# A change to a kernel

A Trainium2 kernel in raw Bass. Each change is traced through the code before it is run; then its result is given, and at the end why.

## The inputs

From the reference program:

~~~python
kernel_name = 'mk_conv_preact_d2_conv_nhwc256_r4_dc814e'
~~~

The reference program's inputs, by name, type and shape:

~~~text
x: float32 [32, 32, 32, 64]
L0_conv_q: float32 [2, 16]
L0_conv_Wk: float32 [64, 32]
L0_conv_Wv: float32 [64, 32]
L0_conv_Wmlp: float32 [32, 4]
L0_conv_alpha: float32 []
L0_conv_We: float32 [4, 3, 3, 64, 64]
L0_conv_be: float32 [4, 64]
L1_conv_t_in_w: float32 [256, 64]
L1_conv_t_conv_w: float32 [128, 4]
L1_conv_t_conv_b: float32 [128]
L1_conv_t_xproj_w: float32 [36, 128]
L1_conv_t_dt_w: float32 [128, 4]
L1_conv_t_dt_b: float32 [128]
L1_conv_t_A_log: float32 [128, 16]
L1_conv_t_D: float32 [128]
L1_conv_t_out_w: float32 [64, 128]
L1_conv_d_in_w: float32 [256, 64]
L1_conv_d_conv_w: float32 [128, 4]
L1_conv_d_conv_b: float32 [128]
L1_conv_d_xproj_w: float32 [36, 128]
L1_conv_d_dt_w: float32 [128, 4]
L1_conv_d_dt_b: float32 [128]
L1_conv_d_A_log: float32 [128, 16]
L1_conv_d_D: float32 [128]
L1_conv_d_out_w: float32 [64, 128]
~~~

## The kernel

This version passes the check below. Parts that the changes do not touch are left out, as marked.

~~~python
from contextlib import ExitStack
import concourse.bass as bass
from concourse import mybir
IMAGES, SIDE, CH = 32, 32, 64
HEADS, DIM_HEAD, EXPERTS, STEPS = 2, 16, 4, 3
PIX = SIDE * SIDE // 2
ROWS2 = SIDE // 2
INNER, STATES, TAPS = 128, 16, 4
SEQS = PIX // SIDE
UNITS = IMAGES * 4
MAIN, ANTI = 3 * 128, 3 * 64
PHASES = 2 * STEPS
PAD = TAPS - 1
WIDE = SIDE + PAD
def build(nc, x_in, wk, q, wvT, wmlp, alpha, we, be, mamba_w, out, mid_x, mid_n):
# ... lines 16 to 19 left out
    def sb(name, shape, dt=f32):
        return ctx.enter_context(nc.sbuf_tensor(name, shape, dt))
    def sem(name):
        return ctx.enter_context(nc.semaphore(name))
    with ctx:
# ... lines 25 to 83 left out
        with ExitStack() as setup_ctx:
# ... lines 85 to 111 left out
            def _(dve):
# ... lines 113 to 149 left out
                nc.vector.tensor_tensor(wk_sb[:], wk_sb[:], q_sb[:], ALU.mult).then_inc(dve_chain, 1)
# ... lines 151 to 153 left out
                for par in range(2):
                    rows = slice(64 * par, 64 * par + 64)
                    for n in range(HEADS):
                        at = 8 * par + 4 * n
# ... lines 158 to 165 left out
                for par in range(2):
                    rows = slice(64 * par, 64 * par + 64)
                    for n in range(HEADS):
                        at = 64 + 8 * par + 4 * n
# ... lines 170 to 205 left out
def stage1(nc, x_in, mid_x, norm_rows, c):
# ... lines 207 to 209 left out
    TEAM = 4
# ... lines 211 to 215 left out
    with ctx:
        def sb(name, shape, dt=f32):
            return ctx.enter_context(nc.sbuf_tensor(name, shape, dt))
        def sem(name):
            return ctx.enter_context(nc.semaphore(name))
        team, two = range(TEAM), range(2)
# ... lines 222 to 253 left out
        allowed = [sb(f"allowed_{g}", [128, TEAM, EXPERTS]) for g in two]
        penalty = [sb(f"penalty_{g}", [128, TEAM, EXPERTS]) for g in two]
        p_route = ctx.enter_context(nc.psum_tensor("p_route", [128, 512], f32))
        p_conv = [ctx.enter_context(nc.psum_tensor(f"p_conv{n}", [128, 512], f32)) for n in range(3)]
        p_modul = [ctx.enter_context(nc.psum_tensor(f"p_modul{b}", [128, 512], f32)) for b in two]
# ... lines 259 to 262 left out
        fresh_in = [sem(f"s1_fresh{g}") for g in two]
        x_loaded = [sem(f"s1_x_loaded{g}") for g in two]
        stored = [sem(f"s1_stored{g}") for g in two]
# ... lines 266 to 301 left out
        def ge(eng, s, value):
            if not isinstance(value, int) or value > 0:
                eng.wait_ge(s, value)
        def each_phase(eng, slot):
            for k in range(PHASES - 1):
                slot(0, k, False, True)
            with eng.Fori(0, BODIES - 1) as i:
                slot(i, PHASES - 1, True, True)
                for k in range(PHASES - 1):
                    slot(i + 1, k, True, True)
            slot(BODIES - 1, PHASES - 1, True, False)
        def norm_in_phase(i, k, before, after):
            if k == PHASES - 1:
                return (4 * i + 2, "in", 0) if after else None
            if k == 0:
                return (4 * i - 1 if before else 1, "in", 1)
            if k in (1, 2) and before:
                return (4 * i - 1 + k, "out", k - 1)
            return None
        def conv_taken(eng, i, k, a):
            if k < PHASES - 2:
                ge(eng, x_step, 16 * i + (4 * k + a + 1))
            else:
                ge(eng, x1_ready, 8 * i + (4 * (k - PHASES + 2) + a + 1))
        @block.sync
        def _(sp):
# ... lines 328 to 339 left out
            def turn(body):
                for g in two:
# ... lines 342 to 344 left out
            for g in two:
                fetch_fresh(0, g)
            sp.wait_ge(zeroed, ZEROS)
            for g in two:
                fetch(0, g)
            for g in two:
                sp.wait_ge(x_norm, g + 1)
                fetch_fresh(1, g)
            with sp.Fori(0, BODIES - 2) as i:
                for g in two:
# ... lines 355 to 358 left out
            for g in two:
                store(BODIES - 1, g)
            for g in two:
                sp.wait_ge(stored[g], 32 * TEAM * BODIES)
        @block.tensor
        def _(pe):
# ... lines 365 to 372 left out
            def score(i, k, a):
                g, t = k % 2, k // 2
                P = i * PHASES + k
                if a == 0:
                    ge(pe, parts_ready, P)
# ... lines 378 to 393 left out
            def modulation(P, a):
                pe.wait_ge(mod_w_ready, P + 1)
                ge(pe, padded_ready, 4 * P + a - 1)
                nc.tensor.matmul(p_modul[a % 2][:], mod_w[:, a, :], attn[:], start=True, stop=True).then_inc(modul_done, 1)
            def conv_main(i, k, a):
# ... lines 399 to 404 left out
                elif k:
                    conv_taken(pe, i, k - 1, a + 1)
                elif not isinstance(i, int) or i:
                    conv_taken(pe, i - 1, PHASES - 1, a + 1)
                for dx in range(3):
                    nc.tensor.matmul(bank[:], w_mixed[g][a][:, 0, dx, :], padded[g][a][:, :, dx:dx + SIDE],
                                     start=(dx == 0), stop=False)
            def conv_anti(i, k, a):
# ... lines 413 to 415 left out
                for dx in range(3):
                    mm = nc.tensor.matmul(bank[:], w_mixed[g][a][:, 1, dx, :], shifted[g][a][:, :, dx:dx + SIDE],
                                          start=False, stop=(dx == 2))
                mm.then_inc(conv_done, 1)
            def slot(i, k, before, after):
                norm = norm_in_phase(i, k, before, after)
                P = i * PHASES + k
                last = (i, k - 1) if k else (i - 1, PHASES - 1)
                runs_conv = k > 0 or before
                if runs_conv:
                    conv_main(*last, 0)
                score(i, k, TEAM - 1)
                swap(P)
                if norm:
                    group_mean(norm[0])
                if runs_conv:
                    conv_anti(*last, 0)
                total(P)
                if norm:
                    group_var(norm[0])
                if runs_conv:
                    conv_main(*last, 1)
                logits(P)
                modulation(P, 0)
                modulation(P, 1)
                if runs_conv:
                    conv_anti(*last, 1)
                    conv_main(*last, 2)
                modulation(P, 2)
                if runs_conv:
                    conv_anti(*last, 2)
                modulation(P, 3)
                if runs_conv:
                    conv_main(*last, 3)
                    conv_anti(*last, 3)
                if after:
                    for a in range(TEAM - 1):
                        score(*((i, k + 1) if k < PHASES - 1 else (i + 1, 0)), a)
# ... lines 454 to 459 left out
            each_phase(pe, slot)
# ... lines 461 to 468 left out
        def _(act):
# ... lines 470 to 479 left out
            def scale_experts(P, a):
                ge(act, w_ready, 4 * P + a - 1)
                b = a % 2
                nc.scalar.mul(mix0[b][:], c["we"][:, 0, :], wsel[:, a, 0:1]).then_inc(scaled, 1)
            def shift(P, g, a):
                ge(act, conv_done, 4 * (P - 2) + a + 1)
# ... lines 486 to 490 left out
            def slot(i, k, before, after):
                P, g = i * PHASES + k, k % 2
                norm = norm_in_phase(i, k, before, after)
                steps = 1 <= k <= PHASES - 2
                act.wait_ge(neg_top_ready, P + 1)
                ge(act, modul_done, 4 * P)
                nc.scalar.activation(attn[:], p_route[0:R, :], ACT.Exp, bias=neg_top[:],
                                     accum_out=parts[0:R, 1:2]).then_inc(exp_done, 1)
                if steps:
                    step_out(i, k - 1, 0)
                act.wait_ge(wexp_in, P + 1)
                nc.scalar.activation(prob[:], logit[:], ACT.Exp, scale=1.0 / 1.5).then_inc(wexp_done, 1)
                if norm:
                    group_root(norm[0])
                if steps:
                    step_out(i, k - 1, 1)
                act.wait_ge(wsel_ready, P + 1)
                scale_experts(P, 0)
                scale_experts(P, 1)
                if steps:
                    step_out(i, k - 1, 2)
                shift(P, g, 0)
                scale_experts(P, 2)
                shift(P, g, 1)
                if steps:
                    step_out(i, k - 1, 3)
                scale_experts(P, 3)
                shift(P, g, 2)
                shift(P, g, 3)
            group_root(0)
            act.wait_ge(zeroed, ZEROS)
            each_phase(act, slot)
# ... lines 523 to 525 left out
        def _(pool):
            for g in two:
                for a in team:
                    nc.gpsimd.memset(padded[g][a][:, :, 0:1], 0.0).then_inc(zeroed, 1)
                    nc.gpsimd.memset(padded[g][a][:, :, SIDE + 1:], 0.0).then_inc(zeroed, 1)
                    nc.gpsimd.memset(xn[g][a][:, :, 0:PAD], 0.0).then_inc(zeroed, 1)
        @block.vector
        def _(dve):
# ... lines 534 to 551 left out
            def norm_variance_in(n):
# ... lines 553 to 555 left out
                chain(nc.vector.tensor_tensor(gn[:, 2, :], gn[:, 1, :], gn[:, 1, :], ALU.mult))
# ... lines 557 to 560 left out
            def norm_apply(n, src, dst, finish):
                dve.wait_ge(gn_rs, n + 1)
                for src_r, dst_r in ((5, 8), (8, 9)):
                    chain(nc.vector.tensor_tensor(gn[:, 6, :], gn[:, src_r, :], gn[:, src_r, :], ALU.mult))
                    chain(nc.vector.tensor_tensor(gn[:, 6, :], gn[:, 6, :], gn[:, 3, :], ALU.mult))
                    chain(nc.vector.tensor_scalar(gn[:, 6, :], gn[:, 6, :], -0.5, 1.5, ALU.mult, ALU.add))
                    chain(nc.vector.tensor_tensor(gn[:, dst_r, :], gn[:, 6, :], gn[:, src_r, :], ALU.mult))
                for a in team:
                    to = dst[a][:] if finish is x_norm else dst[a][:, :, PAD:]
                    x = src[a][:] if finish is x_norm else src[a][:].rearrange("p (j w) -> p j w", w=SIDE)
                    o = nc.vector.tensor_scalar(to, x, gn[:, 0, a:a + 1], gn[:, 9, a:a + 1],
                                                ALU.subtract, ALU.mult)
# ... lines 573 to 587 left out
            def slot(i, k, before, after):
                g, t = k % 2, k // 2
                P = i * PHASES + k
                if k == PHASES - 1 and not isinstance(i, int):
# ... lines 592 to 594 left out
                elif k == PHASES - 1:
                    assert n_links[0] == LINKS, n_links[0]
                    n_links[0], n_links[1] = 0, (BODIES - 1) * LINKS + loop_start[0]
                norm = norm_in_phase(i, k, before, after)
# ... lines 599 to 605 left out
                elif k == 0 and before:
# ... lines 607 to 620 left out
                nc.vector.scalar_tensor_tensor(neg_top[:], top[0:R, :], -1.0, p_small[0:R, P_SWAP],
                                               ALU.mult, ALU.min).then_inc(neg_top_ready, 1)
                if 1 <= k <= 2 * (STEPS - 1):
                    chain(nc.vector.scalar_tensor_tensor(allowed[1 - g][:, :, 0:3], rank[:, :, 0:3], 0.5,
                                                         allowed[1 - g][:, :, 0:3], ALU.is_gt, ALU.mult))
                    chain(nc.vector.tensor_scalar(penalty[1 - g][:], allowed[1 - g][:], -1.0, 1e9, ALU.add, ALU.mult))
# ... lines 627 to 629 left out
                nc.vector.tensor_tensor_reduce(
                    out=scrap[:], in0=p_route[64:64 + R, :], in1=attn[:], scale=1.0, scalar=0.0,
                    op0=ALU.mult, op1=ALU.add, accum_out=parts[0:R, 0:1]).then_inc(parts_ready, 1)
                dve.wait_ge(sum_done, P + 1)
                chain(nc.vector.reciprocal(r[:], p_small[0:R, P_SUM][:, 1:2]))
                chain(nc.vector.tensor_tensor(ratio[:], p_small[0:R, P_SUM][:, 0:1], r[:], ALU.mult))
                nc.vector.tensor_scalar(ratios[:], c["pick"][:].rearrange("p a e -> p (a e)"), ratio[:], None, ALU.mult).then_inc(ratios_ready, 1)
                chain(nc.vector.tensor_scalar(kmap[:], r[:], float(PIX), c["gain"][0:R, 3:4], ALU.mult, ALU.mult))
                ge(dve, modul_done, 4 * P)
                nc.vector.tensor_scalar(mod_w[:].rearrange("p a c -> p (a c)"),
                                        c["spread"][:].rearrange("p a c -> p (a c)"), kmap[:], None,
                                        ALU.mult).then_inc(mod_w_ready, 1)
                if norm:
                    norm_variance(number)
                def modulate(a):
                    dve.wait_ge(modul_done, 4 * P + a + 1)
                    ge(dve, conv_done, 4 * (P - 2) + a + 1)
                    nc.vector.scalar_tensor_tensor(padded[g][a][:, :, 1:SIDE + 1],
                                                   p_modul[a % 2][:].rearrange("p (j w) -> p j w", j=ROWS2), 1.0,
                                                   xc[g][a][:].rearrange("p (j w) -> p j w", j=ROWS2),
                                                   ALU.add, ALU.mult).then_inc(padded_ready, 1)
                dve.wait_ge(logit_done, P + 1)
                chain(nc.vector.tensor_tensor(logit[:], p_small[:, P_LOGIT].rearrange("p (a e) -> p a e", e=EXPERTS),
                                              allowed[g][:], ALU.mult))
                chain(nc.vector.tensor_tensor(logit[:], logit[:], penalty[g][:], ALU.add))
                chain(nc.vector.reduce_max(col[:, 0, :], logit[:], X))
                def per_image(j):
                    return col[:, j, :].unsqueeze(2).broadcast_to([128, TEAM, EXPERTS])
# ... lines 658 to 662 left out
                chain(nc.vector.tensor_tensor(prob[:], prob[:], per_image(2), ALU.mult))
                w_e = prob[:].unsqueeze(3).broadcast_to([128, TEAM, EXPERTS, EXPERTS])
                w_j = prob[:].unsqueeze(2).broadcast_to([128, TEAM, EXPERTS, EXPERTS])
                nc.vector.tensor_tensor(above[:], w_j, w_e, ALU.is_gt)
                chain(nc.vector.tensor_tensor(equal[:], w_j, w_e, ALU.is_equal))
                chain(nc.vector.tensor_tensor(equal[:], equal[:],
                                              c["tie"][:].unsqueeze(1).broadcast_to([128, TEAM, EXPERTS, EXPERTS]), ALU.mult))
                chain(nc.vector.tensor_tensor(above[:], above[:], equal[:], ALU.add))
                chain(nc.vector.reduce_sum(rank[:], above[:], X))
                chain(nc.vector.scalar_tensor_tensor(chosen[:], rank[:], 1.5, prob[:], ALU.is_lt, ALU.mult))
# ... lines 673 to 675 left out
                ge(dve, w_ready, 4 * P)
                nc.vector.tensor_tensor(wsel[:], chosen[:], per_image(5), ALU.mult).then_inc(wsel_ready, 1)
                modulate(1)
                dve.wait_ge(wsel_ready, P + 1)
                chain(nc.vector.tensor_tensor(bias_e[:], wsel[:],
                                              c["be"][:].unsqueeze(1).broadcast_to([128, TEAM, EXPERTS]), ALU.mult))
# ... lines 682 to 684 left out
                def mix_first(a):
                    dve.wait_ge(scaled, 4 * P + a + 1)
                    nc.vector.scalar_tensor_tensor(mix0[a % 2][:], c["we"][:, 1, :], wsel[:, a, 1:2], mix0[a % 2][:],
                                                   ALU.mult, ALU.add).then_inc(mix_ready, 1)
                def mix_second(a):
                    dve.wait_ge(mix_ready, 8 * P + (1, 2, 5, 6)[a])
                    nc.vector.scalar_tensor_tensor(mix0[a % 2][:], c["we"][:, 2, :], wsel[:, a, 2:3], mix0[a % 2][:],
                                                   ALU.mult, ALU.add).then_inc(mix_ready, 1)
                def mix_last(a):
                    dve.wait_ge(mix_ready, 8 * P + (3, 4, 7, 8)[a])
                    ge(dve, conv_done, 4 * (P - 2) + a + 1)
                    nc.vector.scalar_tensor_tensor(w_mixed[g][a][:].rearrange("p m d c -> p (m d c)"), c["we"][:, 3, :],
                                                   wsel[:, a, 3:4], mix0[a % 2][:], ALU.mult, ALU.add).then_inc(w_ready, 1)
# ... lines 698 to 716 left out
            for g in two:
# ... lines 718 to 722 left out
            each_phase(dve, slot)
# ... lines 724 to 728 left out
def stage2(nc, mid_x, norm_rows, out, c):
    f32, bf16 = mybir.dt.float32, mybir.dt.bfloat16
    ACT, ALU = mybir.ActivationFunctionType, mybir.AluOpType
    ident, wi_rows, wi_cols, w_rows, w_cols, d_diag, wcb, wbc, wdt, wdtb, wa, wo = (
        c[k] for k in ("ident", "wi_rows", "wi_cols", "w_rows", "w_cols", "d_diag", "wcb", "wbc", "wdt", "wdtb", "wa", "wo"))
    N = STATES
    HALF = SIDE // 2
    ROWS, COLS = 0, 1
    BODIES = IMAGES - 2
    TURN = 5
    DEEP = 8
    LAG = 5
    AHEAD = 4
    CHUNK = 2
# ... lines 743 to 754 stand in the diff
            return ctx.enter_context(nc.sbuf_tensor(name, shape, dt))
        def ps(name):
            return ctx.enter_context(nc.psum_tensor(name, [128, 512], f32))
        def sem(name):
            return ctx.enter_context(nc.semaphore(name))
        norm_in = [sb(f"norm_in{h}", [128, SEQS * WIDE]) for h in range(2)]
        resid = sb("resid", [128, PIX])
        rows_out = sb("rows_out", [128, SIDE, ROWS2])
        cols_in = sb("cols_in", [128, SIDE, ROWS2 + 2])
        result = sb("result", [128, ROWS2, SIDE])
        two, four = range(2), range(4)
        gate = [sb(f"gate{n}", [128, PIX]) for n in four]
        xconv = [sb(f"xconv{b}", [128, PIX]) for b in two]
        soft = sb("soft", [128, PIX])
# ... lines 769 to 775 stand in the diff
        bc_scratch = [nc.dram_tensor(f"bc_scratch{b}", (STATES, 2, PIX), f32, kind="Internal").ap() for b in two]
        pool_drive = [sb(f"pool_drive{b}", [128, 2, PIX]) for b in two]
        read = sb("read", [128, DEEP, PIX])
        gated = [sb(f"gated{b}", [128, PIX]) for b in two]
        p_a, p_b = ps("p_a"), ps("p_b")
        p_dtx = ps("p_dtx")
        p_drive = ctx.enter_context(nc.psum_tensor("p_drive", [128, 4, 512], f32))
        p_y = ps("p_y")
        norm_loaded = [sem(f"norm_loaded{h}") for h in two]
        resid_loaded = sem("resid_loaded")
        out_stored = sem("out_stored")
        conv_done = sem("conv_done")
# ... lines 788 to 800 left out
        bc_loaded = [sem(f"bc_loaded{k}") for k in range(CHUNKS)]
# ... lines 802 to 804 left out
        drive_moved = sem("drive_moved")
        decay_done = sem("decay_done")
        drive_done = sem("drive_done")
        scan_done = sem("scan_done")
        read_done = sem("read_done")
# ... lines 810 to 813 left out
        cols_ready = sem("cols_ready")
        decay_zeroed = sem("decay_zeroed")
        def ge(eng, s, value):
            if not isinstance(value, int) or value > 0:
                eng.wait_ge(s, value)
        def gate_of(unit):
            m, half, image = unit
            if m == ROWS:
                return half + 2 * image if isinstance(image, int) and image < 2 else half + 2
            return half + 2 * (image - IMAGES + 2) if isinstance(image, int) and image >= IMAGES - 2 else half
        def each_unit(eng, slot):
            first = [(ROWS, v % 2, v // 2) for v in range(4)]
# ... lines 826 to 842 stand in the diff
            def spread_bc(i, unit, b):
                def at(per, more):
                    return per * unit + more if i is None else 4 * per * i + (per * unit + more)
                sp.wait_ge(rows_copied, at(1, 1))
                for j in two:
                    if j:
                        ge(sp, read_done, at(PAIRS, 1 - PAIRS))
                    sp.dma_start(bc_scratch[b][:, j, :], bc_rows[b][STATES * j:STATES * j + STATES, :]).then_inc(rows_stored, 16)
                sp.wait_ge(rows_stored, at(32, 32))
                for k in range(CHUNKS):
                    if k:
                        ge(sp, read_done, at(PAIRS, k + 1 - PAIRS))
                    part = bc_scratch[b][CHUNK * k:CHUNK * k + CHUNK].rearrange("s j n -> (s j n)")
                    sp.dma_start(bc_all[:, CHUNK * k:CHUNK * k + CHUNK, :, :].rearrange("p s j n -> p (s j n)"),
                                 part.partition_broadcast(128)).then_inc(bc_loaded[k], 16)
            def fetch_norm(image, before):
                for h in two:
                    ge(sp, z_done, before + h)
# ... lines 861 to 863 left out
            def store(image):
                sp.wait_ge(left, 4 * image + 6 if not isinstance(image, int) or image < IMAGES - 1 else UNITS)
# ... lines 866 to 886 left out
            for n in range(BODIES - 1, IMAGES):
                for v in range(4 if n == BODIES - 1 else 3):
                    if n < IMAGES - 1:
                        spread_bc(None, 4 * n + 5 + v, (v + 1) % 2)
                    if v == 2:
                        store(n)
                        if n < IMAGES - 1:
                            fetch_resid(n + 1)
            sp.wait_ge(out_stored, 16 * IMAGES)
        @block.tensor
        def _(pe):
            def rows_of(half):
                return norm_in[half][:].rearrange("p (q t) -> p q t", t=WIDE)
            def project_conv(u, unit):
                m, half, image = unit
                if m == ROWS:
                    pe.wait_ge(norm_loaded[half], 32 * image + 32)
                else:
                    pe.wait_ge(cols_ready, image + 1)
                ge(pe, left, u - 2)
                ge(pe, rows_copied, u)
                if m == ROWS:
                    for pair in two:
                        mm = nc.tensor.matmul(p_a[:], w_rows[:, pair, :],
                                              rows_of(half)[:, :, PAD - 2 * pair:PAD - 2 * pair + SIDE],
                                              start=(pair == 0), stop=(pair == 1))
                else:
                    for p, terms in ((0, ((0, 0), (1, 1), (2, 2))), (1, ((3, 0), (4, 1)))):
                        for n, shift in terms:
                            mm = nc.tensor.matmul(p_a[:, 256 * p:256 * p + 256], w_cols[:, n, :],
                                                  cols_in[:, HALF * half:HALF * half + HALF, 2 - shift:2 - shift + ROWS2],
                                                  start=(shift == 0), stop=((n, shift) == terms[-1]))
                mm.then_inc(conv_done, 1)
            def project_z(u, unit):
                m, half, _ = unit
                ge(pe, dt_ready, u)
                if m == ROWS:
                    nc.tensor.matmul(p_b[:], wi_rows[0:CH, INNER:], rows_of(half)[0:CH, :, PAD:],
                                     start=True, stop=True).then_inc(z_done, 1)
                else:
                    for p in two:
                        mm = nc.tensor.matmul(p_b[:, 256 * p:256 * p + 256], wi_cols[p][:, INNER:],
                                              cols_in[:, HALF * half:HALF * half + HALF, 2:], start=True, stop=True)
                    mm.then_inc(z_done, 1)
            def project_bc(u, b, unit):
                m = unit[0]
                pe.wait_ge(xconv_ready, u + 1)
                nc.tensor.matmul(p_a[0:2 * N, :], wbc[m][:], xconv[b][:],
                                 start=True, stop=True).then_inc(bc_done, 1)
            def project_dt(u, b, unit):
                m = unit[0]
                pe.wait_ge(xconv_ready, u + 1)
                pe.wait_ge(gate_ready, u + 1)
                nc.tensor.matmul(p_b[:], wdt[m][:], xconv[b][:], start=True, stop=True).then_inc(dtraw_done, 1)
            def sum_dt(u):
                pe.wait_ge(relu_done, u + 1)
                nc.tensor.matmul(p_b[:], ident[:], relu[:], start=True, stop=False)
                pe.wait_ge(soft_steps, 3 * u + 3)
                nc.tensor.matmul(p_b[:], ident[:], soft[:], start=False, stop=True).then_inc(dt_summed, 1)
            def add_skip(u, b, unit):
                ge(pe, gated_done, u)
                nc.tensor.matmul(p_y[:], d_diag[unit[0]][:], xconv[b][:], start=True, stop=False).then_inc(skip_added, 1)
            def add_state(u, b, s):
                pe.wait_ge(read_done, PAIRS * u + s // 2 + 1)
                nc.tensor.matmul(p_y[:], ident[:], read[:, s % DEEP, :], start=False, stop=(s == N - 1)).then_inc(y_added, 1)
            def project_out(u, b, unit, rows_used):
                m, half, _ = unit
                pe.wait_ge(rows_copied, rows_used)
                pe.wait_ge(gated_done, u + 1)
                if m == ROWS:
                    mm = nc.tensor.matmul(p_a[CH * half:CH * half + CH, :], wo[0][:], gated[b][:],
                                          start=True, stop=True)
                else:
                    pe.wait_ge(resid_loaded, 16 * unit[2] + 16)
                    nc.tensor.matmul(p_a[:, 0:256], ident[:],
                                     resid[:].rearrange("p (j w) -> p w j", w=SIDE)[:, HALF * half:HALF * half + HALF, :],
                                     start=True, stop=False)
                    by_parity = gated[b][:].rearrange("p (n r) -> p n r", r=2)
                    for p in two:
# ... lines 966 to 972 stand in the diff
                    if s >= LAG:
                        add_state(u, b, s - LAG)
                    elif before:
# ... lines 976 to 997 stand in the diff
            project_out(UNITS - 1, 1, (COLS, 1, IMAGES - 1), UNITS)
        @block.scalar
        def _(act):
            def in_order(bank, m):
                if m == ROWS:
                    return bank[:].rearrange("p (q t) -> p q t", t=SIDE)
                return bank[:].rearrange("p (r w j) -> p w j r", r=2, w=HALF)
            def same_shape(ap, m):
                if m == ROWS:
                    return ap.rearrange("p (q t) -> p q t", t=SIDE)
                return ap.rearrange("p (w j r) -> p w j r", w=HALF, r=2)
            def silus(u, b, unit):
                m = unit[0]
                act.wait_ge(conv_done, u + 1)
                ge(act, skip_added, u - 1)
                ge(act, dtx_ready, u - 1)
                nc.scalar.activation(same_shape(xconv[b][:], m), in_order(p_a, m), ACT.Silu,
                                     bias=wcb[m][:]).then_inc(xconv_ready, 1)
                act.wait_ge(z_done, u + 1)
                ge(act, gated_done, u - 3)
                nc.scalar.activation(same_shape(gate[gate_of(unit)][:], m), in_order(p_b, m), ACT.Silu).then_inc(gate_ready, 1)
            def exp_ln_tables():
                nc.scalar.preload_act_table_set("natural_log_exp_and_others")
            def copy_rows(u, b):
                ge(act, rows_stored, 32 * (u - 1))
                act.wait_ge(bc_done, u + 1)
                nc.scalar.copy(bc_rows[b][:], p_a[0:2 * STATES, :]).then_inc(rows_copied, 1)
            def copy_dt(u, b):
                act.wait_ge(dt_summed, u + 1)
                ge(act, decay_done, N * (u - 1))
                nc.scalar.copy(dt[b][:].rearrange("p q t -> p (q t)"), p_b[:]).then_inc(dt_ready, 1)
            def copy_dtx(u, b):
                act.wait_ge(dtx_ready, u + 1)
                ge(act, drive_done, len(BY_DVE) * u)
                nc.scalar.copy(p_dtx[:], dtx[b][:]).then_inc(dtx_copied, 1)
            def soft_step(u, m, k):
                if k == 0:
                    act.wait_ge(dtraw_done, u + 1)
                    ge(act, dt_summed, u)
                    nc.scalar.activation(soft[:], p_b[:], ACT.Abs, bias=wdtb[m][:]).then_inc(soft_steps, 1)
                    nc.scalar.activation(relu[:], p_b[:], ACT.Relu, bias=wdtb[m][:]).then_inc(relu_done, 1)
                elif k == 1:
                    act.wait_ge(soft_steps, 3 * u + 1)
                    nc.scalar.activation(soft[:], soft[:], ACT.Exp, scale=-1.0).then_inc(soft_steps, 1)
                else:
                    act.wait_ge(soft_steps, 3 * u + 2)
                    nc.scalar.activation(soft[:], soft[:], ACT.Ln, bias=1.0).then_inc(soft_steps, 1)
            def leave_rows(u, b, unit):
                _, half, image = unit
                rows = slice(CH * half, CH * half + CH)
                act.wait_ge(proj_done, u + 1)
                ge(act, cols_ready, image)
                nc.scalar.copy(rows_out[rows, :, :].rearrange("p w j -> p j w"),
                               p_a[rows, :].rearrange("p (j w) -> p j w", w=SIDE)).then_inc(left, 1)
            def leave_cols(u, unit):
                _, half, image = unit
                act.wait_ge(proj_done, u + 1)
                ge(act, out_stored, 16 * image)
                cols = slice(HALF * half, HALF * half + HALF)
                nc.scalar.copy(result[:, :, cols].rearrange("p j w -> p w j"),
                               p_a[:, 0:256].rearrange("p (w j) -> p w j", w=HALF)).then_inc(left, 1)
            def hold_rows(rows_unit, cols_unit):
                act.wait_ge(left, rows_unit + 1)
                if cols_unit is not None:
                    act.wait_ge(z_done, cols_unit + 1)
                nc.scalar.copy(cols_in[:, :, 2:], rows_out[:]).then_inc(cols_ready, 1)
# ... lines 1064 to 1078 stand in the diff
                    elif after:
                        decay(u + 1, 1 - b, after[0], s + AHEAD - N)
                    if s + MOVE_LEAD in BY_POOL:
                        move_drive(u, s + MOVE_LEAD)
                    elif s + MOVE_LEAD - N in BY_POOL and after:
# ... lines 1084 to 1118 stand in the diff
            leave_cols(UNITS - 1, (COLS, 1, IMAGES - 1))
        @block.gpsimd
        def _(pool):
# ... lines 1122 to 1128 stand in the diff
                pool.wait_ge(dt_ready, u + 1)
                ge(pool, dtx_copied, u - 1)
                nc.gpsimd.tensor_tensor(dtx[b][:], dt[b][:].rearrange("p q t -> p (q t)"), xconv[b][:],
                                        ALU.mult).then_inc(dtx_ready, 1)
            def make_drive(u, b, s):
                n = BY_POOL.index(s)
                pool.wait_ge(bc_loaded[s // CHUNK], 16 * u + 16)
                if n == 0:
                    pool.wait_ge(dtx_ready, u + 1)
# ... lines 1138 to 1144 stand in the diff
                    elif s + POOL_LEAD - N in BY_POOL and after:
                        make_drive(u + 1, 1 - b, s + POOL_LEAD - N)
                    if s % 2:
                        read_states(u, b, s - 1)
# ... lines 1149 to 1197 stand in the diff
    import numpy as np
    import concourse.bacc as bacc
    from concourse import mybir as mb
    from concourse.bass_utils import run_bass_kernel_spmd as run
    f32 = mb.dt.float32
    nc = bacc.Bacc("TRN2", target_bir_lowering=False, num_devices=1)
    arrays = {}
    def give(name, a):
        a = np.ascontiguousarray(a)
        arrays[name] = a
        return nc.dram_tensor(name, a.shape, f32, kind="ExternalInput").ap()
    def both(a):
        return np.concatenate([a, a], axis=0)
# ... lines 1211 to 1247 left out
~~~

## The check

Each version is built for the chip and then run in the instruction-level simulator with its race detector on. The run must end, and the outputs must be finite and agree with the reference within bounds. A version can fail by a data race, a semaphore race, a deadlock, NaN or inf, wrong values, a read of memory that it has not written, or a refusal by the build. The simulator fills memory that was never written with NaN and refuses most reads of bytes that still belong to an earlier tile.

## Change 1, to the kernel above

~~~diff
--- before.py
+++ after.py
@@ -743,12 +743,12 @@
     CHUNKS = N // CHUNK
     PAIRS = N // 2
     BY_POOL = (0, 8)
-    BY_DVE = tuple(s for s in range(N) if s - s % 2 not in BY_POOL)
-    POOL_LEAD = 4
+    BY_DVE = tuple(p for p in range(PAIRS) if 2 * p not in BY_POOL)
+    POOL_LEAD = 6
     MOVE_LEAD = 2
-    AT = dict(gated=5, project_out=8, leave=10, hold_rows=1,
-              project_in=0, project_z=1, silus=2, project_bc=3, project_dt=3, copy_rows=4, soft=4,
-              sum_dt=7, copy_dt=8, dtx=9, copy_dtx=14)
+    AT = dict(project_out=7, leave=8, hold_rows=1,
+              project_in=9, project_z=10, silus=11, project_bc=12, project_dt=12, copy_rows=13, soft=13,
+              sum_dt=0, copy_dt=1, dtx=5, copy_dtx=15)
     ctx = ExitStack()
     with ctx:
         def sb(name, shape, dt=f32):
@@ -769,7 +769,7 @@
         relu = sb("relu", [128, PIX])
         dt = [sb(f"dt{b}", [128, SEQS, SIDE]) for b in two]
         dtx = [sb(f"dtx{b}", [128, PIX]) for b in two]
-        decays = [sb(f"decays{b}", [128, PIX]) for b in range(DEEP)]
+        decays = sb("decays", [128, DEEP, PIX])
         state = sb("state", [128, DEEP, PIX])
         bc_rows = [sb(f"bc_rows{b}", [2 * STATES, PIX]) for b in two]
         bc_all = sb("bc_all", [128, STATES, 2, PIX])
@@ -826,17 +826,18 @@
             last = [(COLS, v % 2, IMAGES - 2 + v // 2) for v in range(4)]
             def around(i):
                 return [(ROWS, 1, i + 1), (COLS, 0, i), (COLS, 1, i), (ROWS, 0, i + 2), (ROWS, 1, i + 2),
-                        (COLS, 0, i + 1)]
+                        (COLS, 0, i + 1), (COLS, 1, i + 1)]
+            opening = first + [(COLS, 0, 0), (COLS, 1, 0)]
             for v in range(4):
-                slot(v, v % 2, first[v - 1] if v else None, first[v], (first + [(COLS, 0, 0)])[v + 1])
+                slot(v, v % 2, opening[v - 1] if v else None, *opening[v:v + 3])
             with eng.Fori(0, BODIES // TURN) as i:
                 for r in range(TURN):
                     units = around(TURN * i + r)
                     for v in range(4):
-                        slot(4 * TURN * i + (4 + 4 * r + v), v % 2, units[v], units[v + 1], units[v + 2])
+                        slot(4 * TURN * i + (4 + 4 * r + v), v % 2, *units[v:v + 4])
             for v in range(4):
-                slot(UNITS - 4 + v, v % 2, last[v - 1] if v else (ROWS, 1, IMAGES - 1), last[v],
-                     last[v + 1] if v < 3 else None)
+                slot(UNITS - 4 + v, v % 2, last[v - 1] if v else (ROWS, 1, IMAGES - 1),
+                     *(last + [None, None])[v:v + 3])
         block = ctx.enter_context(nc.Block())
         @block.sync
         def _(sp):
@@ -966,7 +967,7 @@
                         mm = nc.tensor.matmul(p_a[CH * p:CH * p + CH, 0:256], wo[1][:], by_parity[:, :, p],
                                               start=False, stop=True)
                 mm.then_inc(proj_done, 1)
-            def slot(u, b, before, unit, after):
+            def slot(u, b, before, unit, after, later):
                 for s in range(N):
                     if s == LAG:
                         add_skip(u, b, unit)
@@ -976,22 +977,24 @@
                         add_state(u - 1, 1 - b, N - LAG + s)
                     if s == AT["project_out"] and before:
                         project_out(u - 1, 1 - b, before, u + 2 if after else UNITS)
-                    if s == AT["project_in"] and after:
-                        project_conv(u + 1, after)
-                    if s == AT["project_z"] and after:
-                        project_z(u + 1, after)
-                    if s == AT["project_bc"] and after:
-                        project_bc(u + 1, 1 - b, after)
-                    if s == AT["project_dt"] and after:
-                        project_dt(u + 1, 1 - b, after)
+                    if s == AT["project_in"] and later:
+                        project_conv(u + 2, later)
+                    if s == AT["project_z"] and later:
+                        project_z(u + 2, later)
+                    if s == AT["project_bc"] and later:
+                        project_bc(u + 2, b, later)
+                    if s == AT["project_dt"] and later:
+                        project_dt(u + 2, b, later)
                     if s == AT["sum_dt"] and after:
                         sum_dt(u + 1)
             pe.wait_ge(padded, 3)
-            project_conv(0, (ROWS, 0, 0))
-            project_z(0, (ROWS, 0, 0))
-            project_bc(0, 0, (ROWS, 0, 0))
-            project_dt(0, 0, (ROWS, 0, 0))
-            sum_dt(0)
+            for h in two:
+                project_conv(h, (ROWS, h, 0))
+                project_z(h, (ROWS, h, 0))
+                project_bc(h, h, (ROWS, h, 0))
+                project_dt(h, h, (ROWS, h, 0))
+                if h == 0:
+                    sum_dt(0)
             each_unit(pe, slot)
             for s in range(N - LAG, N):
                 add_state(UNITS - 1, 1, s)
@@ -1064,15 +1067,15 @@
             def decay(u, b, m, s):
                 if s == 0:
                     act.wait_ge(dt_ready, u + 1)
-                ge(act, scan_done, N * u + s + 1 - DEEP)
-                nc.scalar.activation(decays[s % DEEP][:].rearrange("p (q t) -> p q t", t=SIDE)[:, :, 1:],
+                ge(act, scan_done, PAIRS * u + s // 2 + 1 - DEEP // 2)
+                nc.scalar.activation(decays[:, s % DEEP, :].rearrange("p (q t) -> p q t", t=SIDE)[:, :, 1:],
                                      dt[b][:, :, 1:], ACT.Exp, scale=wa[m][:, s:s + 1]).then_inc(decay_done, 1)
             def move_drive(u, s):
                 n = BY_POOL.index(s)
                 act.wait_ge(pool_drive_done, len(BY_POOL) * u + n + 1)
-                ge(act, scan_done, N * u + s - 2)
+                ge(act, scan_done, PAIRS * u + s // 2 - 1)
                 nc.scalar.copy(p_drive[:, s % 4:s % 4 + 2, :], pool_drive[n][:]).then_inc(drive_moved, 1)
-            def slot(u, b, before, unit, after):
+            def slot(u, b, before, unit, after, later):
                 for s in range(N):
                     if s + AHEAD < N:
                         decay(u, b, unit[0], s + AHEAD)
@@ -1084,35 +1087,35 @@
                         move_drive(u + 1, s + MOVE_LEAD - N)
                     if s == AT["hold_rows"] and unit[:2] == (COLS, 1) and not (isinstance(u, int) and u == UNITS - 1):
                         hold_rows(u - 2, u)
-                    if s == AT["hold_rows"] and isinstance(u, int) and u == 3:
+                    if s == AT["leave"] + 1 and isinstance(u, int) and u == 2:
                         hold_rows(1, None)
                     if s == AT["leave"] and before:
                         if before[0] == ROWS:
                             leave_rows(u - 1, 1 - b, before)
                         else:
                             leave_cols(u - 1, before)
-                    if s == AT["silus"] and after:
-                        silus(u + 1, 1 - b, after)
+                    if s == AT["silus"] and later:
+                        silus(u + 2, b, later)
                         exp_ln_tables()
-                    if s == AT["copy_rows"] and after:
-                        copy_rows(u + 1, 1 - b)
-                    if AT["soft"] <= s < AT["soft"] + 3 and after:
-                        soft_step(u + 1, after[0], s - AT["soft"])
+                    if s == AT["copy_rows"] and later:
+                        copy_rows(u + 2, b)
+                    if AT["soft"] <= s < AT["soft"] + 3 and later:
+                        soft_step(u + 2, later[0], s - AT["soft"])
                     if s == AT["copy_dt"] and after:
                         copy_dt(u + 1, 1 - b)
                     if s == AT["copy_dtx"] and after:
                         copy_dtx(u + 1, 1 - b)
             act.wait_ge(decay_zeroed, DEEP)
-            silus(0, 0, (ROWS, 0, 0))
-            exp_ln_tables()
-            copy_rows(0, 0)
-            for k in range(3):
-                soft_step(0, ROWS, k)
-            copy_dt(0, 0)
-            copy_dtx(0, 0)
-            for s in BY_POOL:
-                if s < MOVE_LEAD:
-                    move_drive(0, s)
+            for h in two:
+                silus(h, h, (ROWS, h, 0))
+                exp_ln_tables()
+                copy_rows(h, h)
+                for k in range(3):
+                    soft_step(h, ROWS, k)
+                if h == 0:
+                    copy_dt(0, 0)
+                    copy_dtx(0, 0)
+            move_drive(0, 0)
             for s in range(AHEAD):
                 decay(0, 0, ROWS, s)
             each_unit(act, slot)
@@ -1122,7 +1125,7 @@
             def read_states(u, b, s):
                 pool.wait_ge(bc_loaded[s // CHUNK], 16 * u + 16)
                 ge(pool, y_added, N * u + s + 2 - DEEP)
-                pool.wait_ge(scan_done, N * u + s + 2)
+                pool.wait_ge(scan_done, PAIRS * u + s // 2 + 1)
                 nc.gpsimd.tensor_tensor(read[:, s % DEEP:s % DEEP + 2, :], state[:, s % DEEP:s % DEEP + 2, :],
                                         bc_all[:, s:s + 2, 1, :], ALU.mult).then_inc(read_done, 1)
             def make_dtx(u, b):
@@ -1138,7 +1141,7 @@
                 ge(pool, drive_moved, len(BY_POOL) * (u - 1) + n + 1)
                 nc.gpsimd.tensor_tensor(pool_drive[n][:], dtx[b][:].unsqueeze(1).broadcast_to([128, 2, PIX]),
                                         bc_all[:, s:s + 2, 0, :], ALU.mult).then_inc(pool_drive_done, 1)
-            def slot(u, b, before, unit, after):
+            def slot(u, b, before, unit, after, later):
                 for s in range(N):
                     if s + POOL_LEAD in BY_POOL:
                         make_drive(u, b, s + POOL_LEAD)
@@ -1149,49 +1152,51 @@
                     if s == AT["dtx"] and after:
                         make_dtx(u + 1, 1 - b)
             make_dtx(0, 0)
-            for s in BY_POOL:
-                if s < POOL_LEAD:
-                    make_drive(0, 0, s)
+            make_drive(0, 0, 0)
             each_unit(pool, slot)
         @block.vector
         def _(dve):
-            def make_drive(u, b, s):
-                if s not in BY_DVE:
-                    return
-                if s == BY_DVE[0]:
+            def make_drives(u, p):
+                if p == BY_DVE[0]:
                     dve.wait_ge(dtx_copied, u + 1)
-                dve.wait_ge(bc_loaded[s // CHUNK], 16 * u + 16)
-                ge(dve, scan_done, N * u + s - 3)
-                nc.vector.tensor_tensor(p_drive[:, s % 4, :], bc_all[:, s, 0, :], p_dtx[:], ALU.mult).then_inc(drive_done, 1)
-            def scan(u, s):
-                dve.wait_ge(decay_done, N * u + s + 1)
-                if s not in BY_DVE:
-                    dve.wait_ge(drive_moved, len(BY_POOL) * u + BY_POOL.index(s - s % 2) + 1)
+                dve.wait_ge(bc_loaded[p], 16 * u + 16)
+                ge(dve, scan_done, PAIRS * u + p - 1)
+                nc.vector.tensor_tensor(p_drive[:, 2 * (p % 2):2 * (p % 2) + 2, :], bc_all[:, 2 * p:2 * p + 2, 0, :],
+                                        p_dtx[:].unsqueeze(1).broadcast_to([128, 2, PIX]), ALU.mult).then_inc(drive_done, 1)
+            def scan_pair(u, p):
+                dve.wait_ge(decay_done, N * u + 2 * p + 2)
+                if p in BY_DVE:
+                    dve.wait_ge(drive_done, len(BY_DVE) * u + BY_DVE.index(p) + 1)
                 else:
-                    dve.wait_ge(drive_done, len(BY_DVE) * u + BY_DVE.index(s) + 1)
-                ge(dve, read_done, PAIRS * u + s // 2 + 1 - DEEP // 2)
-                nc.vector.tensor_tensor_scan(state[:, s % DEEP, :], decays[s % DEEP][:], p_drive[:, s % 4, :], 0.0,
+                    dve.wait_ge(drive_moved, len(BY_POOL) * u + BY_POOL.index(2 * p) + 1)
+                ge(dve, read_done, PAIRS * u + p + 1 - DEEP // 2)
+                at = 2 * p % DEEP
+                nc.vector.tensor_tensor_scan(state[:, at:at + 2, :].rearrange("p s n -> p (s n)"),
+                                             decays[:, at:at + 2, :].rearrange("p s n -> p (s n)"),
+                                             p_drive[:, 2 * (p % 2):2 * (p % 2) + 2, :].rearrange("p s n -> p (s n)"), 0.0,
                                              ALU.mult, ALU.add).then_inc(scan_done, 1)
             def apply_gate(u, b, unit):
                 dve.wait_ge(y_added, N * u + N)
                 dve.wait_ge(gate_ready, u + 1)
                 ge(dve, proj_done, u - 1)
                 nc.vector.tensor_tensor(gated[b][:], gate[gate_of(unit)][:], p_y[:], ALU.mult).then_inc(gated_done, 1)
-            def slot(u, b, before, unit, after):
-                for s in range(N):
-                    if s + 1 < N:
-                        make_drive(u, b, s + 1)
-                    elif after:
-                        make_drive(u + 1, 1 - b, 0)
-                    scan(u, s)
-                    if s == AT["gated"] and before:
+            def slot(u, b, before, unit, after, later):
+                for half in two:
+                    p = 4 * half
+                    scan_pair(u, p)
+                    make_drives(u, p + 1)
+                    make_drives(u, p + 2)
+                    scan_pair(u, p + 1)
+                    if half == 0 and before:
                         apply_gate(u - 1, 1 - b, before)
+                    scan_pair(u, p + 2)
+                    make_drives(u, p + 3)
+                    scan_pair(u, p + 3)
             for h in two:
                 nc.vector.memset(norm_in[h][:], 0.0).then_inc(padded, 1)
             nc.vector.memset(cols_in[:], 0.0).then_inc(padded, 1)
             for s in range(DEEP):
-                nc.vector.memset(decays[s][:], 0.0).then_inc(decay_zeroed, 1)
-            make_drive(0, 0, 0)
+                nc.vector.memset(decays[:, s, :], 0.0).then_inc(decay_zeroed, 1)
             each_unit(dve, slot)
             apply_gate(UNITS - 1, 1, (COLS, 1, IMAGES - 1))
 def kernel(**inputs):
~~~

### Trace

1. The hunks in order.
 - Constants: `BY_DVE` becomes pair numbers, `POOL_LEAD` goes from 4 to 6, and `AT` is rewritten.
 - `decays`: eight tensors become one `[128, DEEP, PIX]`, the same bytes.
 - `each_unit`: passes one more unit, `later`.
 - PE: conv, z, bc and dt run for u+2 (banks `p_a`, `p_b`), `sum_dt` for u+1; the preamble does units 0 and 1.
 - ACT: `decay` and `move_drive` count `scan_done` in pairs; silus, copy_rows and soft run for u+2; the first `hold_rows` moves to slot 2.
 - Pool: `read_states` counts pairs; one preamble drive.
 - DVE: drives and scans handle two states each over two `p_drive` banks; the gate follows scan 1.

2. Unit lists. `opening[v:v+3]` for v=3 gives (ROWS,1,1), (COLS,0,0), (COLS,1,0). In the loop, `*units[v:v+4]` at v=3 gives R0(i+2), R1(i+2), C0(i+1), C1(i+1), and `around` has seven entries. The tail at v=3 gives last[3], None, None. Every `slot` takes six arguments. `gate_of` still yields u mod 4: the first four units use 0..3, loop units COLS 0,1 and ROWS 2,3, and the tail 0..3.

3. Is `xconv[b]` overwritten early? In slot u, `silus(u + 2, b, later)` waits `skip_added` >= u+1, so `add_skip(u)` (PE s=5) is done, and `dtx_ready` >= u+1, so `make_dtx(u)` is done. The bc and dt projections of u precede that skip on PE. For the gate, index (u+2)%4 was last used by u-2; `gated_done` >= u-1 covers it. Closed.

4. Bank `p_a`. In slot u, project_out(u-1) at s=7 waits `rows_copied` >= u+2, which copy_rows(u+1) supplied in slot u-1. `leave` at s=8 raises `left` to u. project_conv(u+2) at s=9 waits `left` >= u and `rows_copied` >= u+2. silus at s=11 reads, bc at s=12 waits `xconv_ready`, copy_rows at s=13 reads. The next project_out needs `rows_copied` >= u+3. No overlap.

5. Bank `p_b`, `soft` and `relu`. project_z(u+2) waits `dt_ready` >= u+2, met by copy_dt(u+1) at s=1. dt waits `gate_ready`. soft_step(u+2) waits `dt_summed` >= u+2, met by sum_dt(u+1) at s=0. `sum_dt` waits `relu_done` and `soft_steps` 3u+3 in its own index. copy_dt(u+1) into dt[1-b] waits `decay_done` >= 16u; make_dtx(u-1), the other reader, was covered when silus(u+1) waited `dtx_ready` >= u. Closed.

6. `p_drive` banks. Pair p uses banks 2(p%2) and the next.
 - make_drives(2) waits `scan_done` >= 8u+1, pair 0 finished; make_drives(3) waits 8u+2; make_drives(5) waits 8u+4, pair 3.
 - move_drive(u,8), banks 0 and 1, waits 8u+3: pair 2 done.
 - move_drive(u+1,0) waits 8u+7: pair 6 done, while pair 7 sits in banks 2 and 3.
 - `p_dtx` is rewritten after `drive_done` >= 6(u+1), and `BY_DVE` has six pairs (1,2,3,5,6,7).

 The Trainium skill's PSUM page makes same-bank, same-quadrant access by two engines a collision; each handover has a wait.

7. Does joining two scans leak state from one sequence to the next? `decays` is zeroed, and `decay` writes only `[:, :, 1:]` of each 32-long run. Column 512 therefore has decay 0 and the carry vanishes. Operands: SBUF decays, PSUM drive, SBUF output. The drive multiply has one PSUM tensor input, `p_dtx`, beside SBUF `bc_all`, which the same PSUM page permits (a VectorE instruction may take at most one); the output is fp32. Adjacent slots merge to 1024 contiguous elements.

8. Ring reuse. decay s waits 8u + s//2 - 3, so pair s//2-4 is scanned. scan_pair waits `decay_done` 16u+2p+2, both decays, and `read_done` 8u+p-3, so the state's last occupant is read. read_states waits 8u + s//2 + 1, the scan of its own pair. All shift consistently from states to pairs.

9. Pool. `POOL_LEAD` 6 gives make_drive(u,8) at s=2 and make_drive(u+1,0) at s=10. The latter needs `dtx_ready` u+2 from its own make_dtx at s=5, `bc_loaded[0]` for u+1 (whose load waits `read_done` >= 8u+1), and `drive_moved` 2u+1. ACT consumes it at s=14. At s=10 Pool has only had to finish issuing pairs 0..4. No cycle. copy_dtx(u+1) at s=15 follows.

10. Does the DVE gate after scan 1 form a cycle? It waits `y_added` 16u, which PE reaches at s=4 with add_state(u-1,15), from reads of unit u-1. scan 1 needs `read_done` >= 8u-2, also unit u-1. Pool's pair-2 read follows scan 2, and make_dtx follows it; nothing in the PE prefix s=0..4 needs these. sum_dt at s=0 needs soft from slot u-1. add_skip at s=5 waits `gated_done` u. project_out at s=7 also needs that gate and earlier copies. Closed.

11. `cols_in`. At u=2, leave_rows(1) at s=8 makes `left` 2, and `hold_rows(1, None)` at s=9 then passes, giving `cols_ready` 1. PE's project_conv(4) at slot 2, s=9 waits for it. leave_rows(2) in slot 3 needs `cols_ready` 1. In slot 5, hold_rows(3,5) waits `z_done` 6, issued back in slot 3. Unit 8's conv in slot 6 waits `cols_ready` 2. Order holds.

12. Preamble. PE: unit 0 through sum_dt(0), then conv(1), where z(1) waits `dt_ready` 1. ACT: copy_dt(0) and copy_dtx(0), then silus(1). copy_dtx(0) needs only Pool's make_dtx(0). move_drive(0,0) needs `bc_loaded[0]` 16 from the spread of unit 0, whose `read_done` values are not positive and are skipped by `ge`. `bc_rows[1]` is free, since copy_rows(1) waits 0. Closed.

13. SP is unchanged, yet project_conv(u+2) now asks for `norm_loaded` at slot u, s=9. Could SP be stuck in spread_bc(u+1)? Its chunk 6 waits `read_done` >= 8u+7. With PE blocked at s=9, `y_added` is 16u+5 and the read of pair 6 needs 16u+6, so a fetch placed after spread_bc(u+1) would deadlock. For the loop, the printed tail from n=29 has no `fetch_norm`, although image 31 is projected in that turn. It must therefore be fetched at n=28 or earlier, before spread_bc(121), where it is needed at slot 120. That end is safe.

 The place of image 1's fetch relative to spread_bc(1) stands in left-out lines. It is needed in slot 0, and the printed lines show no bad order. This remains a residual risk.

14. Other SP links. copy_rows(u+2) waits `rows_stored` 32(u+1), that is spread(u), which finishes with reads of u-1. SP's own wait on 32 per unit keeps the next stores behind. `bc_all` chunk k is reloaded only after pair k's read, which follows its scan and drive. The last units: copy_rows(127) comes in slot 125, and project_out(126) uses `UNITS`. The tail calls close.

15. Weighing. Every printed buffer handover has a matching wait, and the paired scan is reset by the zero decay column. The riskiest new access is the write of `xconv[b]` two units ahead, closed by `ge(act, skip_added, u - 1)` with `ge(act, dtx_ready, u - 1)`. The remaining doubt is a hang from the unseen opening of the SP queue. The forecast is a pass.

Verdict before the run: it passes the check (chance of passing: 77 in 100).

### Result

The version deadlocked.

~~~text
DeadlockException: Deadlock detected!
simulate(): machine quiescent with 5 timeline(s) still parked — deadlock:
  Core 0: ACT waits for PE, PE waits for ACT.
  The program has branches, so an instruction said to be still to come may never run.
  Core 0: ACT is stuck at I-9463 (EventSemaphore, just before kernel.py:1017): conv_done (Sem154) is 126 and must be >= 127. PE I-6824 (Matmult, kernel.py:917) would add 1, but comes 5 instructions after I-6819, where PE is stuck; 1 more instruction would add to it.
  Core 0: PE is stuck at I-6819 (EventSemaphore, just before kernel.py:917): cols_ready (Sem188) is 31 and must be >= 32. ACT I-9501 (TensorCopy, kernel.py:1066) would add 1, but comes 25 instructions after I-9463, where ACT is stuck.
  Core 0: DVE is stuck at I-14315 (EventSemaphore, just before kernel.py:1174): decay_done (Sem180) is 2000 and must be >= 2002. ACT I-9471 (Activation, kernel.py:1071) would add 1, but comes 7 instructions after I-9463, where ACT is stuck; 47 more instructions would add to it.
  Core 0: PL is stuck at I-11592 (EventSemaphore, just before kernel.py:1129): y_added (Sem184) is 1989 and must be >= 1990. PE I-6826 (Matmult, kernel.py:952) would add 1, but comes 6 instructions after I-6819, where PE is stuck; 58 more instructions would add to it.
  Core 0: SP is stuck at I-4821 (DMACopy, kernel.py:857): read_done (Sem183) is 998 and must be >= 999. PL I-11593 (TensorTensor, kernel.py:1129) would add 1, but comes 1 instruction after I-11592, where PL is stuck; 25 more instructions would add to it.
~~~

## Trying a fix

PE lacks `cols_ready` 32, so it issues no matmul that would bring `conv_done` to 127, where ACT is parked; the other three engines follow. The change's `project_conv(u + 2, later)` with `project_in=9` projects unit 126, (COLS, 0, 31), in tail slot 124. It waits `cols_ready` 32. The increment still comes from `hold_rows(u - 2, u)` in slot 125, behind slot 124's `silus(126)`. In the loop, slots 5+4i hold and slots 6+4i project; only the tail puts image 31's columns directly behind image 30's. The opening was moved to slot 2, the tail was not. The last hold must run in slot 124, after `leave_rows(123)` at s=8 and before silus at s=11, keep the `z_done` 126 wait for `cols_in`, and not repeat in slot 125.

~~~diff
--- before.py
+++ after.py
@@ -1086,8 +1086,8 @@
                     elif s + MOVE_LEAD - N in BY_POOL and after:
                         move_drive(u + 1, s + MOVE_LEAD - N)
-                    if s == AT["hold_rows"] and unit[:2] == (COLS, 1) and not (isinstance(u, int) and u == UNITS - 1):
+                    if s == AT["hold_rows"] and unit[:2] == (COLS, 1) and not isinstance(u, int):
                         hold_rows(u - 2, u)
-                    if s == AT["leave"] + 1 and isinstance(u, int) and u == 2:
-                        hold_rows(1, None)
+                    if s == AT["leave"] + 1 and isinstance(u, int) and u in (2, UNITS - 4):
+                        hold_rows(u - 1, u + 1 if u > 2 else None)
                     if s == AT["leave"] and before:
                         if before[0] == ROWS:
~~~

In slot 124 the hold waits `left` 124, supplied at s=8 after project_out(123), and `z_done` 126, supplied by project_z(125) in slot 123. PE then projects unit 126 before ACT's silus(126). `cols_ready` still ends at 32, and no buffer grows. The early overwrite of `cols_in` is safe because image 30's last reader is that z. The final slots have never run, so a hidden tail fault remains possible, though their printed waits close. Chance of passing: 90 in 100.

The patched version passed the check.

The run confirms that the moved hold ends the deadlock and that no race or wrong value shows in the tail; the patched version was not run on a chip. The patch cures the fault and gives up no part of the change. Its wait on `left` is needed, since the hold reads the `rows_out` that `leave_rows(123)` has just written and no other printed wait orders the two. The try asked to keep the wait on `z_done` 126 as well; that order is needed for `cols_in`, but the wait itself adds nothing here, because ACT's `silus(125)` in slot 123 has already waited for `z_done` 126. Its two edits were not tested apart, though the code shows that both are needed for exactly one last hold. The printed lines show no further place to mend.

## Why change 1 failed

A wait can be met only if its increment is not queued behind a wait for its own result. In the kernel before the change, the conv ran one unit ahead: in slot 125, ACT's `hold_rows` at s=1 stood before its silus at s=2, so the order held in the tail too. By the code, no other increment can meet either wait, so a chip would hang too (not run there).

The trace in hindsight. Step 11 went wrong. It ran the `cols_in` handover for slots 2, 3, 5 and 6 and closed with "Order holds", which is true of the opening and the loop. The tail was not traced there, although step 2 had covered its unit list. `last` puts (COLS,1,30) directly before (COLS,0,31), with no row units between them, and carrying step 11's check to slots 124 and 125 shows the inversion.

Step 14's "The tail calls close" was false. Step 15's statement that every printed handover has a matching wait was no ground for a pass: a matching wait does not show that its increment can be reached. Step 13 placed the remaining doubt on the SP queue, which the message shows parked only behind Pool. The patched version left that queue untouched and passed.

To carry over. When a projection moves from one unit ahead to two, recheck in the loop, and again in the prologue and the epilogue, where the unit order differs, that each producer (`hold_rows`) still precedes on its own queue the wait (`silus`) that needs its consumer's result.
